# A change to a kernel

A Trainium2 kernel in raw Bass. Each change is traced through the code before it is run; then its result is given, and at the end why.

## The inputs

From the reference program:

~~~python
kernel_name = 'mk_sandwich_d2_jaxref_r8_d3a8d1'
~~~

The reference program's inputs, by name, type and shape:

~~~text
L0_attn_x: float32 [4, 512, 128]
L0_attn_norm_in_g: float32 [128]
L0_attn_norm_in_b: float32 [128]
L0_attn_Wqkv: float32 [6, 384, 128]
L0_attn_bqkv: float32 [6, 384]
L0_attn_Wo: float32 [6, 128, 128]
L0_attn_bo: float32 [6, 128]
L0_attn_ln1_g: float32 [6, 128]
L0_attn_ln1_b: float32 [6, 128]
L0_attn_ln2_g: float32 [6, 128]
L0_attn_ln2_b: float32 [6, 128]
L0_attn_W1: float32 [6, 512, 128]
L0_attn_b1: float32 [6, 512]
L0_attn_W2: float32 [6, 128, 512]
L0_attn_b2: float32 [6, 128]
L0_ffn_W_r: float32 [128, 128]
L0_ffn_W_k: float32 [128, 128]
L0_ffn_W_v: float32 [128, 128]
L0_ffn_mu_r: float32 [128]
L0_ffn_mu_k: float32 [128]
L1_attn_wq: float32 [128, 128]
L1_attn_wk: float32 [128, 128]
L1_attn_wv: float32 [128, 128]
L1_attn_wo: float32 [128, 128]
L1_attn_w_phase: float32 [128, 2]
L1_attn_carrier: float32 [16]
L1_attn_lock: float32 [16]
L1_attn_bandwidth: float32 [16]
L1_attn_active_mask: bool [16]
L1_ffn_W1: float32 [128, 32]
L1_ffn_b1: float32 [32]
L1_ffn_W2: float32 [32, 8]
L1_ffn_b2: float32 [8]
L1_ffn_Wa: float32 [8, 128, 512]
L1_ffn_Wb: float32 [8, 512, 128]
~~~

## The kernel

This version passes the check below. Parts that the changes do not touch are left out, as marked.

~~~python
from contextlib import ExitStack
import concourse.bass as bass
from concourse import mybir
P = 128
BATCH, SEQ = 4, 512
TILES = SEQ // P
HEADS, HEAD = 16, 8
GROUPS = 4
LANES = HEADS // GROUPS
PAIRS = HEADS // 2
LAYERS, HIDDEN = 6, 512
CHUNKS = HIDDEN // P
EXPERTS, ROUTER, TOP = 8, 32, 3
WINDOW = 125
QROLES = (0, 0, 0, 1, 1, 2)
KROLES = (0, 1, 2, 0, 1, 0)
ROLES = len(QROLES)
ROWS = ROLES * HEAD
MAXROW = 2 * ROWS
PARTS = 2
CONTRACT = MAXROW + PARTS
VW = HEAD + 1
EPS = 1e-5
LOG_EPS = 1e-6
NEG = -1e30
LOWEST = -3.0e38
SLOTS = HEADS
SCALE = float(1.0 / HEAD ** 0.5)
F32 = mybir.dt.float32
BF16 = mybir.dt.bfloat16
I32 = mybir.dt.int32
U32 = mybir.dt.uint32
ALU = mybir.AluOpType
ACT = mybir.ActivationFunctionType
AX = mybir.AxisListType
BQ, BK = 0, 1
BO, G1, H1, G2, H2, B2, B1 = range(7)
DCOLS = 6 + CHUNKS
class Windowed:
    keys = TILES + 1
    fills = [[(0, 0, 256, 0), (1, 128, 256, 256)], [(2, 256, 256, 0), (3, 384, 256, 256)]]
    pieces = [[(0, 0, 128, 0), (1, 0, 256, 128), (2, 128, 128, 384)],
              [(2, 256, 128, 0), (3, 256, 256, 128), (4, 384, 128, 384)]]
    widths = [512, 512]
# ... lines 45 to 51 stand in the diff
    keys = TILES
    fills = [[(0, 0, 128, 0), (1, 0, 256, 128)], [(2, 0, 384, 0)], [(3, 0, 512, 0)]]
    pieces = [[(0, 0, 512, 0)], [(1, 128, 384, 0)], [(2, 256, 256, 0), (3, 384, 128, 256)]]
    widths = [512, 384, 384]
    values = [(0, 0, 0, 512), (1, 512, 128, 384), (2, 896, 256, 256), (3, 1152, 384, 128)]
    width = 1280
    split = 1
    maxima = Windowed.maxima
    place = {}
class Unit:
    def __init__(self, n, parity, count, base=None):
        self.n = n
        self.par = parity
        self.there = not isinstance(n, int) or 0 <= n < count
    def value(self, per, k):
        return self.n * per + k
def needed(value):
    return not isinstance(value, int) or value > 0
def count(eng, value):
    return value if isinstance(value, int) else eng.to_reg(value)
def attention(nc, env, geo, full, units, loop):
    NF, NQ = len(geo.fills), len(geo.pieces)
    PF, PQ = NF * HEADS, NQ * HEADS
    COUNT = units
    KT = geo.keys
    KW = KT * P
    K0 = KW - SEQ
    ident, identb = env["ident"], env["identb"]
    state = env["state"]
    source, result = env["source"], env["result"]
    with ExitStack() as ctx:
        def sb(name, shape, dt=F32):
            return ctx.enter_context(nc.sbuf_tensor(f"{geo.__name__}_{name}", shape, dt))
        def ps(name):
            return ctx.enter_context(nc.psum_tensor(f"{geo.__name__}_{name}", [P, 512], F32))
        used = []
        def sem(name):
            used.append(ctx.enter_context(nc.semaphore(f"{geo.__name__}_{name}")))
            return used[-1]
        wqk = sb("wqk", [P, 2 * P])
        wv = sb("wv", [P, P])
        acols = sb("acols", [P, 2])
        bvb = sb("bvb", [P, P])
        wo = sb("wo", [P, P])
        xs = sb("xs", [P, 2, SEQ])
        bqs = sb("bqs", [P, 1])
        zeros = sb("zeros", [P, P])
        qf, kf = sb("qf", [P, SEQ]), sb("kf", [P, KW])
        qparts, kparts = sb("qparts", [P, 3, SEQ], BF16), sb("kparts", [P, 3, KW], BF16)
        qpack = sb("qpack", [P, PAIRS, SEQ], BF16)
        kpack = sb("kpack", [P, PAIRS, KW], BF16)
        qz = sb("qz", [P, 2, HEADS, SEQ], BF16)
        keys = sb("keys", [P, 2, PAIRS, KW], BF16)
        VALS = KT * HEADS * VW
        vals = sb("vals", [P, 2, VALS + 32])
        junk = sb("junk", [P, 2 * TILES, 512], BF16)
        mx = sb("mx", [P, 2, HEADS, TILES])
        mparts = sb("mparts", [P, TILES, PARTS, HEADS // 2], BF16)
        mrows = sb("mrows", [PARTS * HEADS // 2, SEQ], BF16)
        probs = sb("probs", [P, 2, LANES, geo.width])
        sums = sb("sums", [P, GROUPS, SEQ])
        recips = sb("recips", [P, TILES, HEADS])
        otok = sb("otok", [P, TILES, P])
        ocat = sb("ocat", [P, SEQ])
        if full:
            w1, w2 = sb("w1", [P, HIDDEN]), sb("w2", [P, CHUNKS, P])
            dcols = sb("dcols", [P, DCOLS])
            y = sb("y", [P, 2, SEQ])
            stats, mv = sb("stats", [P, TILES, 6]), sb("mv", [P, TILES, 2])
            veps, rstd = sb("veps", [P, TILES]), sb("rstd", [P, TILES])
            minus_mean, offset = sb("minus_mean", [P, TILES]), sb("offset", [P, TILES])
            ztok = sb("ztok", [P, TILES, P])
            xmid = sb("xmid", [P, SEQ])
            hid = env["rows"]
        st_ps = [ps("st0"), ps("st1")]
        fill_ps = [ps("fill0"), ps("fill1")]
        sum_ps = ps("sum")
        m0, m1, m2 = ps("m0"), ps("m1"), ps("m2")
        ready = sem("ready")
        wa_loaded, wv_loaded, wd_loaded = sem("wa_loaded"), sem("wv_loaded"), sem("wd_loaded")
        wo_loaded = sem("wo_loaded")
        x_loaded = sem("x_loaded")
        v_proj, v_ready = sem("v_proj"), sem("v_ready")
        q_proj, k_proj = sem("q_proj"), sem("k_proj")
        q_bias, q_evac, k_evac = sem("q_bias"), sem("q_evac"), sem("k_evac")
# ... lines 137 to 141 left out
        mparts_turned, mrows_ready, max_loaded = sem("mparts_turned"), sem("mrows_ready"), sem("max_loaded")
# ... lines 143 to 145 left out
        otok_turned, ocat_ready, out_proj, y_ready = (sem("otok_turned"), sem("ocat_ready"), sem("out_proj"),
                                                      sem("y_ready"))
# ... lines 148 to 151 left out
        hid_proj, hid_ready, ffn_proj = sem("hid_proj"), sem("hid_ready"), sem("ffn_proj")
        WA, WV, WD = (2, 2, 3) if full else (1, 1, 0)
        READY = 8
        NLN = 2 if full else 1
        MASKS = 2 * LANES + 1 if full else 2 * LANES
        KF = max(K0 - 1, 0)
        QD = KD = 16 * ROLES
        def vhead(par, kt, h):
            at = (kt * HEADS + h) * VW
            return vals[:, par, at:at + 32]
        def vview(par):
            return vals[:, par, 0:VALS].rearrange("p (t h c) -> p t h c", h=HEADS, c=VW)
        def layer(u):
            return u.n // BATCH
        def x_of(u):
            if isinstance(u.n, int):
                return source[:, u.n % BATCH, :]
            return source[:, bass.ds(u.n % BATCH, 1), :].rearrange("p a t -> p (a t)")
        def out_of(u):
            if isinstance(u.n, int):
                return result[:, u.n % BATCH, :]
            return result[:, bass.ds(u.n % BATCH, 1), :].rearrange("p a t -> p (a t)")
        def steps(eng, body):
            if loop is None:
                for k in range(units + LAST):
                    body(k, k % 2)
                return
            for k in range(loop[0]):
                body(k, k % 2)
            with eng.Fori(loop[0], loop[1], 2) as k:
                body(k, 0)
                body(k + 1, 1)
            for k in range(loop[1], units + LAST):
                body(k, k % 2)
        def stage_units(k, par):
            return [Unit(k - s, (par - s) % 2, COUNT) for s in range(5)]
        def sum_turn(s, c, d):
            return {5: (c, 0, 0), 7: (c, 0, 1), 9: (c, 1, 0), 10: (c, 1, 1), 13: (c, 2, 0), 14: (c, 2, 1),
                    1: (d, 3, 0), 2: (d, 3, 1)}.get(s)
        LAST = 4 if full else 3
        ctx.callback(lambda: clear(nc, used))
        block = ctx.enter_context(nc.Block())
        @block.tensor
        def _(pe):
            def scores_t(c, h, q):
                at = h * NQ + q
                if needed(c.value(PQ, at - 1)):
                    pe.wait_ge(exped, c.value(PQ, at - 1))
                if at == 0:
                    pe.wait_ge(heads_loaded, c.value(48, 48))
                    pe.wait_ge(max_loaded, c.value(32, 16))
                if h == HEADS // 2 and q == 0:
                    pe.wait_ge(max_loaded, c.value(32, 32))
                for n, (kt, q0, nq, col) in enumerate(geo.pieces[q]):
                    mm = pe.matmul(st_ps[at % 2][:, col:col + nq], keys[0:CONTRACT, c.par, h // 2, kt * P:kt * P + P],
                                   qz[0:CONTRACT, c.par, h, q0:q0 + nq], start=True, stop=True)
                mm.then_inc(st_filled, 1)
            def scores(u, h, f):
                at = h * NF + f
                if needed(u.value(PF, at - 1)):
                    pe.wait_ge(maxed, u.value(PF, at - 1))
                if at == 0:
                    pe.wait_ge(heads_loaded, u.value(48, 48))
                for i, k0, nk, col in geo.fills[f]:
                    mm = pe.matmul(fill_ps[at % 2][:, col:col + nk], qz[0:MAXROW, u.par, h, i * P:i * P + P],
                                   keys[0:MAXROW, u.par, h // 2, k0:k0 + nk], start=True, stop=True)
                mm.then_inc(filled, 1)
            def weighted(u, g, turn):
                if turn == 0:
                    pe.wait_ge(masked, u.value(GROUPS * MASKS, MASKS * (g + 1)))
                    pe.wait_ge(v_ready, u.value(1, 1))
                    if needed(u.value(GROUPS, g)):
                        pe.wait_ge(sums_ready, u.value(GROUPS, g))
                for n, (kt, col, q0, nq) in enumerate(geo.values):
                    if (n >= geo.split) != (turn == 1):
                        continue
                    for j in range(LANES):
                        mm = pe.matmul(sum_ps[32 * j:32 * j + 32, q0:q0 + nq], vhead(u.par, kt, LANES * g + j),
                                       probs[:, g % 2, j, col:col + nq], start=(n == 0),
                                       stop=True, skip_group_check=True)
                if turn == 1:
                    mm.then_inc(summed, 1)
            def turn4(bank, src, done):
# ... lines 235 to 258 stand in the diff
                mm.then_inc(mparts_turned, 1)
            def project_qk(a, b, which):
                if which == 0:
                    pe.wait_ge(wa_loaded, (layer(a) + 1) * 16 * WA)
                    pe.wait_ge(x_loaded, a.value(16, 16))
                    if b.there:
                        pe.wait_ge(v_ready, b.value(1, 1))
                else:
                    pe.wait_ge(q_evac, a.value(2, 2))
                pe.matmul(m2[:, :], wqk[:, which * P:(which + 1) * P], xs[:, a.par, :], start=True, stop=True
                          ).then_inc(q_proj if which == 0 else k_proj, 1)
            def turn_sums(d, c, i):
                bank = m1 if i % 2 else m0
                pe.wait_ge(sums_ready, d.value(GROUPS, GROUPS))
                if i == 0 and full:
                    if needed(d.value(CHUNKS, 0)):
                        pe.wait_ge(hid_ready, d.value(CHUNKS, 0))
                if i == 0 and not full:
                    if needed(d.value(1, 0)):
                        pe.wait_ge(ocat_ready, d.value(1, 0))
                if i == 1:
                    if c.there:
                        pe.wait_ge(mrows_ready, c.value(2, 2))
                    if not full and needed(d.value(1, 0)):
                        pe.wait_ge(y_ready, d.value(1, 0))
                if i >= 2:
                    pe.wait_ge(otok_ready, d.value(TILES, i - 1))
                for g in range(GROUPS):
                    mm = pe.transpose(bank[:, g * P:(g + 1) * P], sums[:, g, i * P:(i + 1) * P], ident[:, :])
                mm.then_inc(sums_turned, 1)
            def turn_otok(d):
                pe.wait_ge(otok_ready, d.value(TILES, TILES))
                turn4(m0, lambda i: otok[:, i, :], otok_turned)
            def project_out(d):
                pe.wait_ge(ocat_ready, d.value(1, 1))
                pe.wait_ge(wo_loaded, (layer(d) + 1) * 16)
                pe.matmul(m1[:, :], wo[:, :], ocat[:, :], start=True, stop=True).then_inc(out_proj, 1)
            def turn_y(d, ln):
                bank = m0 if ln == 0 else m2
                pe.wait_ge(y_ready, d.value(2, ln + 1))
                if ln == 0:
                    pe.wait_ge(ocat_ready, d.value(1, 1))
                turn4(bank, lambda i: y[:, ln, i * P:(i + 1) * P], y_turned)
            def turn_z(u, ln):
                pe.wait_ge(z_ready, u.value(2, ln + 1))
                turn4(m0 if ln == 0 else m2, lambda i: ztok[:, i, :], z_turned)
            def hidden(d, f):
                if f == 0:
                    pe.wait_ge(ln_ready, d.value(2, 1))
                    pe.wait_ge(wd_loaded, (layer(d) + 1) * 16 * WD)
                if f >= 2:
# ... lines 310 to 318 stand in the diff
                    mm.then_inc(ffn_proj, 1)
            pe.wait_ge(ready, READY)
            def first_part(s, a, b, c, d, e):
                turn = sum_turn(s, c, d)
# ... lines 323 to 343 stand in the diff
                if s == 4:
                    if d.there:
                        turn_sums(d, c, 2)
                        turn_sums(d, c, 3)
                    if e.there and full:
                        turn_z(e, 1)
                if s == 5 and d.there:
                    turn_otok(d)
                if s == 6 and d.there:
                    project_out(d)
                if s == 7:
                    if d.there and full:
                        turn_y(d, 0)
                    if a.there:
                        project_qk(a, b, 0)
                if s == 9 and a.there:
                    project_qk(a, b, 1)
                if s == 10 and d.there and full:
                    turn_z(d, 0)
                if s == 11 and d.there and full:
                    hidden(d, 0)
                    hidden(d, 1)
# ... lines 366 to 374 stand in the diff
                    place = geo.place.get(s, "first")
                    heads = geo.maxima.get(s, ()) if b.there else ()
                    if place == "first" and c.there:
                        for q in range(NQ):
                            scores_t(c, s, q)
                    if heads:
                        for f in range(NF):
                            scores(b, heads[0], f)
                    first_part(s, a, b, c, d, e)
                    if place == "middle" and c.there:
                        for q in range(NQ):
                            scores_t(c, s, q)
                    if len(heads) > 1:
                        for f in range(NF):
                            scores(b, heads[1], f)
                    second_part(s, a, b, c, d, e)
                    if place == "last" and c.there:
                        for q in range(NQ):
                            scores_t(c, s, q)
            steps(pe, step)
        @block.scalar
        def _(act):
            def exponent(c, h, q):
                at = h * NQ + q
                g, j = divmod(h, LANES)
                act.wait_ge(st_filled, c.value(PQ, at + 1))
                if j == 0 and q == 0:
                    if needed(c.value(GROUPS, g - 1)):
                        act.wait_ge(summed, c.value(GROUPS, g - 1))
                w, col = geo.widths[q], sum(geo.widths[:q])
                act.activation(probs[:, g % 2, j, col:col + w], st_ps[at % 2][:, 0:w], ACT.Exp).then_inc(exped, 1)
            def copy_sums(u, g):
                act.wait_ge(summed, u.value(GROUPS, g + 1))
                if needed(u.value(TILES, 0)):
                    act.wait_ge(sums_turned, u.value(TILES, 0))
                act.copy(sums[:, g, :], sum_ps[:, :]).then_inc(sums_ready, 1)
            def evacuate_q(a):
                act.wait_ge(q_proj, a.value(1, 1))
                act.wait_ge(wa_loaded, (layer(a) + 1) * 16 * WA)
                if full:
                    act.mul(bqs[:, :], acols[:, BQ:BQ + 1], SCALE).then_inc(q_bias, 1)
                    act.wait_ge(q_bias, a.value(1, 1))
                if needed(a.value(QD, 0)):
                    act.wait_ge(q_packed, a.value(QD, 0))
                bias = bqs[:, 0:1] if full else 0.0
                act.activation(qf[:, :], m2[:, :], ACT.Identity, bias=bias, scale=SCALE).then_inc(q_evac, 1)
                act.activation(qparts[:, 0, :], m2[:, :], ACT.Identity, bias=bias, scale=SCALE).then_inc(q_evac, 1)
            def evacuate_k(a):
                bias = acols[:, BK:BK + 1] if full else 0.0
                act.wait_ge(k_proj, a.value(1, 1))
                if needed(a.value(KD, 0)):
                    act.wait_ge(k_packed, a.value(KD, 0))
                if full:
                    act.activation(kf[:, K0 - 1:K0], zeros[:, 0:1], ACT.Identity, bias=bias)
                    act.activation(kparts[:, 0, K0 - 1:K0], zeros[:, 0:1], ACT.Identity, bias=bias)
                act.activation(kf[:, K0:KW], m2[:, :], ACT.Identity, bias=bias).then_inc(k_evac, 1)
                act.activation(kparts[:, 0, K0:KW], m2[:, :], ACT.Identity, bias=bias).then_inc(k_evac, 1)
            def copy_parts(u, half):
# ... lines 433 to 439 stand in the diff
                    act.wait_ge(out_proj, d.value(1, 0))
                act.copy(ocat[:, :], m0[:, :]).then_inc(ocat_ready, 1)
            def copy_out(d):
                act.wait_ge(out_proj, d.value(1, 1))
                act.copy(out_of(d), m1[:, :]).then_inc(y_ready, 1)
            def scale_rows(u, ln):
                act.wait_ge(offset_ready, u.value(2, ln + 1))
                if needed(u.value(2, ln)):
                    act.wait_ge(z_turned, u.value(2, ln))
                bank = m0 if ln == 0 else m2
                for i in range(TILES):
                    z = act.activation(ztok[:, i, :], bank[:, i * P:(i + 1) * P], ACT.Identity, bias=offset[:, i:i + 1],
                                       scale=rstd[:, i:i + 1])
                z.then_inc(z_ready, 1)
            def norm_out(d, ln):
                act.wait_ge(z_turned, d.value(2, ln + 1))
                gain, shift = (G1, H1) if ln == 0 else (G2, H2)
                if ln == 0:
                    if needed(d.value(2, 0)):
                        act.wait_ge(y_ready, d.value(2, 0))
                    if needed(d.value(CHUNKS, 0)):
                        act.wait_ge(hid_proj, d.value(CHUNKS, 0))
                    act.wait_ge(wd_loaded, (layer(d) + 1) * 16 * WD)
                act.activation(xmid[:, :] if ln == 0 else out_of(d), (m0 if ln == 0 else m2)[:, :], ACT.Identity,
                               bias=dcols[:, shift:shift + 1], scale=dcols[:, gain:gain + 1]).then_inc(ln_ready, 1)
            def gelu(d):
                if needed(d.value(1, 0)):
                    act.wait_ge(ffn_proj, d.value(1, 0))
                for f in range(CHUNKS):
                    act.wait_ge(hid_proj, d.value(CHUNKS, f + 1))
                    act.activation(hid[:, f, :], (m1 if f % 2 else m0)[:, :], ACT.Gelu,
                                   bias=dcols[:, B1 + f:B1 + f + 1]).then_inc(hid_ready, 1)
            act.wait_ge(ready, READY)
            def step(k, par):
                a, b, c, d, e = stage_units(k, par)
                for s in range(SLOTS):
                    if s == 5 and e.there and full:
                        norm_out(e, 1)
                    if s == 11 and d.there and full:
# ... lines 479 to 484 stand in the diff
                    turn = sum_turn(s, c, d)
                    if turn and turn[2] == 1 and turn[0].there:
                        copy_sums(turn[0], turn[1])
                    if s == 2:
                        if c.there:
                            copy_parts(c, 1)
                        if e.there and full:
                            scale_rows(e, 1)
                    if s == 5 and d.there:
                        copy_heads(d)
                    if s == 6 and d.there and not full:
                        copy_out(d)
                    if s == 8 and a.there:
                        evacuate_q(a)
                    if s == 9 and d.there and full:
# ... lines 500 to 507 stand in the diff
            def maxima(u, h, f):
                at = count(dve, u.value(PF, h * NF + f + 1))
                dve.wait_ge(ready, READY)
                dve.wait_ge(filled, at)
                for n, (i, k0, nk, col) in enumerate(geo.fills[f]):
                    tt = dve.tensor_tensor_reduce(junk[:, h % 2 * TILES + i, 0:nk], fill_ps[(h * NF + f) % 2][:, col:col + nk],
                                                  env["mask"][:, env["mask"].shape[1] - nk:], 1.0, LOWEST,
                                                  ALU.add, ALU.max, mx[:, u.par, h, i:i + 1])
                tt.then_inc(maxed, 1)
            def parts(u, half):
                H = HEADS // 2
                top = mx[:, u.par, half * H:(half + 1) * H, :].rearrange("p h i -> p i h")
                dve.wait_ge(maxed, u.value(PF, NF * H * (half + 1)))
                if needed(u.value(2, half)):
                    dve.wait_ge(mparts_turned, u.value(2, half))
                dve.tensor_scalar(mparts[:, :, 0, :], top, -1.0, None, ALU.mult).then_inc(part_step, 1)
                dve.wait_ge(part_step, u.value(2, half + 1))
                dve.scalar_tensor_tensor(out=mparts[:, :, 1, :], in0=top, scalar=-1.0, in1=mparts[:, :, 0, :],
                                         op0=ALU.mult, op1=ALU.subtract).then_inc(mparts_ready, 1)
            def take_values(b):
                dve.wait_ge(v_proj, b.value(1, 1))
                dve.wait_ge(wv_loaded, (layer(b) + 1) * 16 * WV)
                if needed((b.n - 1) * GROUPS):
                    dve.wait_ge(summed, (b.n - 1) * GROUPS)
                v = vview(b.par)
                p4 = m2[:, :].rearrange("p (t h c) -> p t h c", h=HEADS, c=HEAD)
                if full:
                    dve.tensor_scalar(v[:, 0, :, 0:HEAD], bvb[:, :].rearrange("p (h c) -> p h c", c=HEAD),
                                      env["last_row"][:, 0:1], None, ALU.mult)
                    bias = bvb[:, :].rearrange("p (o h c) -> p o h c", o=1, c=HEAD).to_broadcast([P, TILES, HEADS, HEAD])
                    dve.tensor_tensor(v[:, 1:, :, 0:HEAD], p4, bias, ALU.add).then_inc(v_ready, 1)
                else:
                    g = env["gate"][:, (b.n % BATCH) * TILES:(b.n % BATCH + 1) * TILES, :]
                    dve.tensor_copy(v[:, :, :, HEAD:VW], g.unsqueeze(3))
                    dve.tensor_tensor(v[:, :, :, 0:HEAD], p4, g.unsqueeze(3).to_broadcast([P, TILES, HEADS, HEAD]),
                                      ALU.mult).then_inc(v_ready, 1)
            def normalise_heads(d, i):
                bank = (m1 if i % 2 else m0)[:, :].rearrange("p (h c) -> p h c", c=32)
                dve.wait_ge(sums_turned, d.value(TILES, i + 1))
                if i == 0:
                    if needed(d.value(1, 0)):
                        dve.wait_ge(otok_turned, d.value(1, 0))
                dve.reciprocal(recips[:, i, :], bank[:, :, HEAD:HEAD + 1].rearrange("p h c -> p (h c)")
                               ).then_inc(recip_ready, 1)
                per = TILES * (1 if full else 2)
                if not full:
                    dve.wait_ge(recip_ready, d.value(per, 2 * i + 1))
                    dve.tensor_tensor(recips[:, i, :], recips[:, i, :], env["active"][:, :], ALU.mult
                                      ).then_inc(recip_ready, 1)
                dve.wait_ge(recip_ready, d.value(per, (i + 1) * (1 if full else 2)))
                dve.tensor_tensor(otok[:, i, :].rearrange("p (h c) -> p h c", c=HEAD), bank[:, :, 0:HEAD],
                                  recips[:, i, :].unsqueeze(2).to_broadcast([P, HEADS, HEAD]), ALU.mult
                                  ).then_inc(otok_ready, 1)
            def residual(d, ln):
                if ln == 0:
                    dve.wait_ge(out_proj, d.value(1, 1))
                    dve.wait_ge(wd_loaded, (layer(d) + 1) * 16 * WD)
                    if needed(d.value(2, 0)):
                        dve.wait_ge(y_turned, d.value(2, 0))
                    dve.scalar_tensor_tensor(out=y[:, 0, :], in0=m1[:, :], scalar=dcols[:, BO:BO + 1], in1=out_of(d),
                                             op0=ALU.add, op1=ALU.add).then_inc(y_ready, 1)
                else:
                    dve.wait_ge(ffn_proj, d.value(1, 1))
                    dve.scalar_tensor_tensor(out=y[:, 1, :], in0=m2[:, :], scalar=dcols[:, B2:B2 + 1], in1=xmid[:, :],
                                             op0=ALU.add, op1=ALU.add).then_inc(y_ready, 1)
            def normalise(d, ln):
                dve.wait_ge(y_turned, d.value(2, ln + 1))
                bank = m0 if ln == 0 else m2
                for i in range(TILES):
                    bn = dve.bn_stats(stats[:, i, :], bank[:, i * P:(i + 1) * P])
                bn.then_inc(stats_ready, 1)
                at, before = count(dve, d.value(2, ln + 1)), count(dve, d.value(2, ln))
                dve.wait_ge(ready, READY)
                dve.wait_ge(stats_ready, at)
                if needed(before):
                    dve.wait_ge(offset_ready, before)
                for i in range(TILES):
                    bn = dve.bn_aggr(mv[:, i, :], stats[:, i, :])
                bn.then_inc(mv_ready, 1)
            def rests(a, which):
# ... lines 588 to 590 left out
                else:
                    dve.wait_ge(k_evac, a.value(2, 2))
# ... lines 593 to 599 left out
            if needed(READY - 1):
# ... lines 601 to 610 left out
            def step(k, par):
                a, b, c, d, e = stage_units(k, par)
                for s in range(SLOTS):
# ... lines 614 to 623 left out
                    if b.there:
                        for h in geo.maxima.get(s, ()):
                            for f in range(NF):
                                maxima(b, h, f)
# ... lines 628 to 643 left out
        def _(pool):
# ... lines 645 to 673 left out
            def root(u, ln):
# ... lines 675 to 677 left out
                if needed(before):
# ... lines 679 to 714 left out
        def _(sp):
# ... lines 716 to 736 left out
            def load_x(a):
                if full:
                    if needed((a.n - BATCH + 1) * 2):
# ... lines 740 to 742 left out
                if needed(a.n - 1):
# ... lines 744 to 750 left out
            def pack(a):
# ... lines 752 to 754 left out
                if needed(a.value(48, 0)):
# ... lines 756 to 765 left out
            def spread(b):
# ... lines 767 to 772 left out
                if needed((b.n - 1) * PQ):
# ... lines 774 to 777 left out
                for j in range(2):
                    sp.dma_start(qz[ROWS * j:ROWS * (j + 1), b.par, j:HEADS:2, :],
                                 qpack[ROWS * j:ROWS * (j + 1), :, :]).then_inc(heads_loaded, 16)
            def load_max(u, half):
                H = HEADS // 2
                at = count(sp, u.value(2, half + 1))
                sp.wait_ge(ready, READY)
                sp.wait_ge(mrows_ready, at)
                sp.dma_start(qz[MAXROW:CONTRACT, u.par, H * half:H * (half + 1), :], mrows[:, :]).then_inc(max_loaded, 16)
# ... lines 787 to 791 left out
            def step(k, phase):
# ... lines 793 to 796 left out
                if new and phase == 0 and a.there:
                    at = count(sp, a.value(2, 0))
                    sp.wait_ge(ready, READY)
                    sp.wait_ge(k_evac, at)
# ... lines 801 to 814 left out
                if new and phase == 0 and a.there:
                    at = count(sp, a.value(1, 0))
                    sp.wait_ge(ready, READY)
                    sp.wait_ge(v_ready, at)
# ... lines 819 to 840 left out
def rows_phase(nc, env, name, src, rounds, dest, after=None):
    stream, rows = env["stream"], env["rows"]
    ident = env["ident"]
    with ExitStack() as ctx:
# ... lines 845 to 864 left out
        def _(pe):
# ... lines 866 to 870 left out
            if dest is not None:
                for b in range(BATCH):
                    if needed((rounds - 1) * BATCH + b + 1):
# ... lines 874 to 878 left out
        def _(dve):
            for r in range(rounds):
# ... lines 881 to 883 left out
                elif src is None and r > 0:
# ... lines 885 to 887 left out
                for b in range(BATCH):
                    if first_src:
                        dve.wait_ge(src_turned, b + 1)
                    elif src is not None:
                        dve.wait_ge(added, b + 1)
                    else:
                        if needed(r * BATCH):
# ... lines 895 to 917 left out
        def _(pool):
            for r in range(rounds):
                for b in range(BATCH):
                    n = r * BATCH + b + 1
                    cut = slice(b * TILES, (b + 1) * TILES)
                    if needed(n):
                        pool.wait_ge(mv_ready, n)
                    pool.tensor_scalar(veps[:, cut], mv[:, cut, 1], EPS, None, ALU.add).then_inc(veps_ready, 1)
                    if needed(n):
# ... lines 927 to 930 left out
        def _(act):
            if dest is not None:
                for b in range(BATCH):
# ... lines 934 to 937 left out
                    else:
                        act.copy(dest(b), turned_out[b][:, :]).then_inc(dest_ready, 1)
# ... lines 940 to 947 left out
def mix_phase(nc, env, src, dest):
    with ExitStack() as ctx:
# ... lines 950 to 957 left out
        diff, xr, xk = sb("diff", [P, BATCH, SEQ]), sb("xr", [P, BATCH, SEQ]), sb("xk", [P, BATCH, SEQ])
        gate, kpos, ksq = sb("gate", [P, BATCH, SEQ]), sb("kpos", [P, BATCH, SEQ]), sb("ksq", [P, BATCH, SEQ])
# ... lines 960 to 965 left out
        def _(dve):
            for b in range(BATCH):
                now, prev = src[:, b, 1:SEQ + 1], src[:, b, 0:SEQ]
# ... lines 969 to 981 left out
        def _(pe):
            for b in range(BATCH + 1):
                if b < BATCH:
                    pe.wait_ge(shifted, 2 * b + 1)
                    if needed(b - 1):
# ... lines 987 to 989 left out
                    if needed(b - 1):
# ... lines 991 to 993 left out
                if b >= 1:
                    if needed(b):
                        pe.wait_ge(squared, b)
                    if needed(b - 2):
# ... lines 998 to 1007 left out
def gate_phase(nc, env, src):
    import math
    N = BATCH * TILES
    with ExitStack() as ctx:
# ... lines 1012 to 1023 left out
        arg, turns, whole = sb("arg", [P, 2, HEADS]), sb("turns", [P, 2, HEADS]), sb("whole", [P, 2, HEADS], I32)
        wholef, trig = sb("wholef", [P, 2, HEADS]), sb("trig", [P, 2, HEADS])
        ibw, unlock = sb("ibw", [P, HEADS]), sb("unlock", [P, HEADS])
        t1, t2, win = sb("t1", [P, N, HEADS]), sb("t2", [P, N, HEADS]), sb("win", [P, N, HEADS])
# ... lines 1028 to 1052 left out
        def _(dve):
# ... lines 1054 to 1058 left out
            def per_tile(t):
                return t[:, :].unsqueeze(2).to_broadcast([P, N, HEADS])
            def per_head(t):
                return t.unsqueeze(1).to_broadcast([P, N, HEADS])
# ... lines 1063 to 1102 left out
def experts_phase(nc, env, src, dest):
    with ExitStack() as ctx:
# ... lines 1105 to 1115 left out
        wa, wb = sb("wa", [P, len(jobs), HIDDEN]), sb("wb", [P, len(jobs), CHUNKS, P])
# ... lines 1117 to 1122 left out
        hid = sb("hid", [P, 2, CHUNKS, SEQ])
# ... lines 1124 to 1128 left out
        hid_proj, hid_ready, z_proj, z_added = sem("hid_proj"), sem("hid_ready"), sem("z_proj"), sem("z_added")
# ... lines 1130 to 1142 left out
        def _(pe):
# ... lines 1144 to 1151 left out
            for n in range(len(jobs) + 1):
                if n < len(jobs):
                    pe.wait_ge(wa_loaded[n], 16)
                    for f in range(CHUNKS):
                        if n >= 1:
                            pe.wait_ge(hid_ready, CHUNKS * (n - 1) + f + 1)
                        pe.matmul(hid_ps[f][:, :], wa[:, n, f * P:(f + 1) * P], src[:, jobs[n][0], 1:SEQ + 1],
                                  start=True, stop=True).then_inc(hid_proj, 1)
                if n >= 1:
# ... lines 1161 to 1163 left out
                    for f in range(CHUNKS):
                        pe.wait_ge(hid_ready, CHUNKS * (n - 1) + f + 1)
                        mm = pe.matmul(z_ps[(n - 1) % 2][:, :], wb[:, n - 1, f, :], hid[:, (n - 1) % 2, f, :],
                                       start=(f == 0), stop=(f == CHUNKS - 1))
                    mm.then_inc(z_proj, 1)
        @block.scalar
        def _(act):
            act.wait_ge(hr_proj, 1)
            act.activation(hr[:, :], r_ps[0:ROUTER, 0:BATCH], ACT.Tanh, bias=b1[:, 0:1], scale=1.0 / SEQ
# ... lines 1173 to 1176 left out
            for n in range(len(jobs)):
                if n >= 2:
                    act.wait_ge(z_proj, n - 1)
                for f in range(CHUNKS):
                    act.wait_ge(hid_proj, CHUNKS * n + f + 1)
                    act.activation(hid[:, n % 2, f, :], hid_ps[f][:, :], ACT.Gelu_apprx_tanh).then_inc(hid_ready, 1)
        @block.vector
        def _(dve):
# ... lines 1185 to 1189 left out
            dve.tensor_reduce(pooled[:, :], src[:, :, 1:SEQ + 1], AX.X, ALU.add).then_inc(pooled_ready, 1)
# ... lines 1191 to 1204 left out
            for n, (b, r) in enumerate(jobs):
# ... lines 1206 to 1208 left out
                dve.scalar_tensor_tensor(out=dest[:, b, :], in0=z_ps[n % 2][:, :], scalar=weight[:, b, r:r + 1],
                                         in1=src[:, b, 1:SEQ + 1] if r == 0 else dest[:, b, :],
                                         op0=ALU.mult, op1=ALU.add).then_inc(z_added, 1)
def program(nc, dram, out):
    with ExitStack() as ctx:
# ... lines 1214 to 1219 left out
        feats = sb("feats", [P, BATCH, SEQ + 1])
        made = sb("made", [P, BATCH, SEQ])
        positions = sb("positions", [P, SEQ])
        norm_in, last_row = sb("norm_in", [P, 2]), sb("last_row", [P, 1])
        minus_half = sb("minus_half", [P, BATCH * TILES])
        window_mask, causal_mask = sb("window_mask", [P, 2 * P]), sb("causal_mask", [P, SEQ])
        gate, active = sb("gate", [P, BATCH * TILES, HEADS]), sb("active", [P, HEADS])
        mixw, mu = sb("mixw", [P, 3 * P]), sb("mu", [P, 2])
        w_phase, head_rows, active_int = sb("w_phase", [P, 2]), sb("head_rows", [P, 3, HEADS]), sb("active_int", [P, HEADS], I32)
# ... lines 1229 to 1261 left out
        rows_phase(nc, env, "after_layers", state, 2, lambda b: feats[:, b, 1:SEQ + 1])
        mix_phase(nc, env, feats, made)
        rows_phase(nc, env, "after_mix", made, 2, lambda b: feats[:, b, 1:SEQ + 1])
        gate_phase(nc, env, feats)
        env.update(state=None, source=feats[:, :, 1:SEQ + 1], result=made, mask=causal_mask,
                   weights={n: dram["c" + n] for n in ("wqk", "wv", "wo")})
        attention(nc, env, Causal, False, BATCH, None)
        rows_phase(nc, env, "after_attention", made, 2, lambda b: feats[:, b, 1:SEQ + 1])
        experts_phase(nc, env, feats, made)
        rows_phase(nc, env, "after_experts", made, 1, None)
def lay_out(v):
# ... lines 1273 to 1278 left out
    half = P // 2
    phase = np.arange(SEQ, dtype=np.float32)[:, None] / (
        np.float32(10000.0) ** (np.arange(half, dtype=np.float32) / np.float32(half - 1)))[None, :]
    q = np.arange(P)[:, None]
    c = np.arange(2 * P)[None, :]
    k = np.arange(SEQ)[None, :] - (SEQ - P)
    d = {
        "x": v["L0_attn_x"].reshape(BATCH * SEQ, P),
# ... lines 1287 to 1298 left out
        "w2": T(v["L0_attn_W2"]).reshape(L, CHUNKS, P, P).transpose(0, 2, 1, 3).reshape(L, P, CHUNKS * P),
        "dcols": np.concatenate([np.stack([v["L0_attn_" + n] for n in ("bo", "ln1_g", "ln1_b", "ln2_g", "ln2_b", "b2")],
                                          axis=2), v["L0_attn_b1"].reshape(L, CHUNKS, P).transpose(0, 2, 1)], axis=2),
# ... lines 1302 to 1307 left out
        "head_rows": np.broadcast_to(np.stack([v["L1_attn_carrier"], v["L1_attn_lock"], v["L1_attn_bandwidth"]])[None],
                                     (P, 3, HEADS)),
        "active_int": np.broadcast_to(v["L1_attn_active_mask"].astype(np.int32)[None], (P, HEADS)),
# ... lines 1311 to 1316 left out
        "wb": v["L1_ffn_Wb"].reshape(EXPERTS, CHUNKS, P, P).transpose(0, 2, 1, 3).reshape(EXPERTS, P, CHUNKS * P),
    }
    return {n: np.ascontiguousarray(a) for n, a in d.items()}
def kernel(**inputs):
# ... lines 1321 to 1329 left out
    out = nc.dram_tensor("out", (BATCH * SEQ, P), F32, kind="ExternalOutput").ap()
    program(nc, dram, out)
    r = _run(nc, [arrays], core_ids=[0])
    return r.results[0]["out"].reshape(BATCH, SEQ, P)
~~~

## The check

Each version is built for the chip and then run in the instruction-level simulator with its race detector on. The run must end, and the outputs must be finite and agree with the reference within bounds. A version can fail by a data race, a semaphore race, a deadlock, NaN or inf, wrong values, a read of memory that it has not written, or a refusal by the build. The simulator fills memory that was never written with NaN and refuses most reads of bytes that still belong to an earlier tile.

## Change 1, to the kernel above

~~~diff
--- before.py
+++ after.py
@@ -45,7 +45,7 @@
     values = [(0, 0, 0, 128), (1, 128, 0, 256), (2, 384, 128, 256), (3, 640, 256, 256), (4, 896, 384, 128)]
     width = 1024
     split = 3
-    maxima = {4: (0,), 5: (1,), 6: (2,), 7: (3,), 8: (4, 5), 9: (6,), 10: (7, 8), 11: (9,), 12: (10, 11), 13: (12, 13),
+    maxima = {4: (0,), 5: (1,), 6: (2,), 7: (3,), 8: (4,), 9: (5,), 10: (6, 7), 11: (8, 9), 12: (10, 11), 13: (12, 13),
               14: (14,), 15: (15,)}
     place = {0: "last", 1: "last", 2: "last", 3: "last", 4: "middle", 13: "last", 14: "last", 15: "last"}
 class Causal:
@@ -235,24 +235,28 @@
                 for i in range(TILES):
                     mm = pe.transpose(bank[:, i * P:(i + 1) * P], src(i), ident[:, :])
                 mm.then_inc(done, 1)
-            def project_v(b, e):
+            def project_v(b, c, e):
                 pe.wait_ge(wv_loaded, (layer(b) + 1) * 16 * WV)
                 pe.wait_ge(k_evac, b.value(2, 2))
                 if full and e.there:
                     pe.wait_ge(ln_ready, e.value(2, 2))
+                if c.there:
+                    pe.wait_ge(mrows_ready, c.value(2, 1))
                 for i in range(TILES):
                     mm = pe.matmul(m2[:, i * P:(i + 1) * P], xs[:, b.par, i * P:(i + 1) * P], wv[:, :],
                                    start=True, stop=True)
                 mm.then_inc(v_proj, 1)
-            def turn_parts(u, half, d):
-                bank = m1[:, :].bitcast(BF16)
+            def turn_parts(u, half, a, e):
+                bank = (m2 if half == 0 else m1)[:, :].bitcast(BF16)
                 pe.wait_ge(mparts_ready, u.value(2, half + 1))
-                if needed(u.value(2, half)):
-                    pe.wait_ge(mrows_ready, u.value(2, half))
-                if half == 0 and d.there and full:
-                    pe.wait_ge(hid_ready, d.value(CHUNKS, CHUNKS))
-                elif half == 0 and d.there:
-                    pe.wait_ge(y_ready, d.value(1, 1))
+                if half == 0 and a.there:
+                    pe.wait_ge(k_evac, a.value(2, 2))
+                elif half == 0:
+                    pe.wait_ge(v_ready, u.value(1, 1))
+                if half == 1 and e.there and full:
+                    pe.wait_ge(hid_ready, e.value(CHUNKS, CHUNKS))
+                elif half == 1 and e.there:
+                    pe.wait_ge(y_ready, e.value(1, 1))
                 for i in range(TILES):
                     mm = pe.transpose(bank[0:PARTS * HEADS // 2, i * P:(i + 1) * P],
                                       mparts[:, i, :, :].rearrange("p a h -> p (a h)"), identb[:, :])
@@ -310,9 +314,9 @@
                     pe.wait_ge(hid_ready, d.value(CHUNKS, f - 1))
                 pe.matmul((m1 if f % 2 else m0)[:, :], w1[:, f * P:(f + 1) * P], xmid[:, :], start=True, stop=True
                           ).then_inc(hid_proj, 1)
-            def second(d, f, a):
-                if f == 0 and a.there:
-                    pe.wait_ge(k_evac, a.value(2, 2))
+            def second(d, f, b):
+                if f == 0 and b.there:
+                    pe.wait_ge(mrows_ready, b.value(2, 1))
                 pe.wait_ge(hid_ready, d.value(CHUNKS, f + 1))
                 mm = pe.matmul(m2[:, :], w2[:, f, :], hid[:, f, :], start=(f == 0), stop=(f == CHUNKS - 1))
                 if f == CHUNKS - 1:
@@ -323,21 +327,23 @@
                 if turn and turn[0].there:
                     weighted(*turn)
                 if s == 6 and b.there:
-                    project_v(b, e)
+                    project_v(b, c, e)
+                if s == 12 and b.there:
+                    turn_parts(b, 0, a, e)
                 if not (full and d.there):
                     return
                 if s == 12:
                     hidden(d, 2)
                 if s == 13:
-                    second(d, 0, a)
-                    second(d, 1, a)
+                    second(d, 0, b)
+                    second(d, 1, b)
                 if s == 14:
-                    second(d, 3, a)
+                    second(d, 3, b)
             def second_part(s, a, b, c, d, e):
                 if s == 0 and e.there and full:
                     turn_y(e, 1)
                 if s == 2 and c.there:
-                    turn_parts(c, 1, d)
+                    turn_parts(c, 1, a, e)
                 if s == 3 and d.there:
                     turn_sums(d, c, 0)
                     turn_sums(d, c, 1)
@@ -366,9 +372,7 @@
                 if s == 12 and d.there and full:
                     hidden(d, 3)
                 if s == 13 and d.there and full:
-                    second(d, 2, a)
-                if s == 14 and b.there:
-                    turn_parts(b, 0, d)
+                    second(d, 2, b)
             def step(k, par):
                 a, b, c, d, e = stage_units(k, par)
                 for s in range(SLOTS):
@@ -433,7 +437,7 @@
                 act.wait_ge(mparts_turned, u.value(2, half + 1))
                 if needed(u.value(32, 16 * half)):
                     act.wait_ge(max_loaded, u.value(32, 16 * half))
-                act.copy(mrows[:, :], m1[:, :].bitcast(BF16)[0:PARTS * HEADS // 2, 0:SEQ]).then_inc(mrows_ready, 1)
+                act.copy(mrows[:, :], (m1 if half else m2)[:, :].bitcast(BF16)[0:PARTS * HEADS // 2, 0:SEQ]).then_inc(mrows_ready, 1)
             def copy_heads(d):
                 act.wait_ge(otok_turned, d.value(1, 1))
                 if needed(d.value(1, 0)):
@@ -479,6 +483,8 @@
                         norm_out(d, 0)
                     if s == 12 and d.there and full:
                         gelu(d)
+                    if s == 12 and b.there:
+                        copy_parts(b, 0)
                     if c.there:
                         for q in range(NQ):
                             exponent(c, s, q)
@@ -500,8 +506,6 @@
                         scale_rows(d, 0)
                     if s == 10 and a.there:
                         evacuate_k(a)
-                    if s == 14 and b.there:
-                        copy_parts(b, 0)
             steps(act, step)
         @block.vector
         def _(dve):
~~~

### Trace

1. The hunks in order.
   - `maxima`: the slots for heads 4 to 9 shift (shared by `Causal`).
   - `project_v`: takes `c` and waits `mrows_ready`; bank m2.
   - `turn_parts`: half 0 goes to m2 and half 1 stays in m1, with new waits on `k_evac`, `v_ready`, `hid_ready` and `y_ready`. The `mrows_ready` wait goes.
   - `second`: the `k_evac(a)` wait becomes `mrows_ready(b)`; m2.
   - `first_part` and `second_part`: `turn_parts(b, 0, a, e)` is called at s == 12, before `hidden(d, 2)`; the call at s == 14 goes.
   - `copy_parts`: source is m2 for half 0.
   - Scalar `step`: `copy_parts(b, 0)` moves from s == 14, after the exponents, to s == 12, before them.

2. `maxima`. Slots 4 to 15 now give 0, 1, 2, 3, 4, 5, (6,7), (8,9), (10,11), (12,13), 14, 15. That is sixteen heads, ascending, each once, so `u.value(PF, h * NF + f + 1)` still counts correctly. Head 7 still falls in slot 10. The Vector call of `parts(b, 0)` is in lines left out, so its slot is not judged.

3. Bank m2, in a step with all units present. `project_v(b)` at s 6 is read by `take_values`. `project_qk(a, 0)` waits `v_ready`, and `project_qk(a, 1)` waits `q_evac` at 2n+2. `turn_parts(b, 0)` waits `k_evac, a.value(2, 2)`, which counts both ScalarE reads of m2. With `a` absent, it waits `v_ready` of b, the last reader. `second(d, 0, b)` then waits `mrows_ready, b.value(2, 1)`, the copy out of m2. In the non-full geometry there is no `second`. There the next m2 writer is `project_v` of the next step, and its new `pe.wait_ge(mrows_ready, c.value(2, 1))` names the same copy. m2 closes.

4. Is an accumulation in m2 broken? The order is f = 0, 1, 2 at s 13 and f = 3 at s 14, with nothing else in m2 between. The Trainium skill's PSUM page says `first_mm` clears the bits of the whole bank in the written quadrants, and f = 0 starts afresh after the transposes. Sound.

5. Bank m1, half 1. The last m1 reader of the previous step is `gelu` f = 3 (full) or `copy_out` (non-full), on the unit now called e. The new waits are `hid_ready, e.value(CHUNKS, CHUNKS)` and `y_ready, e.value(1, 1)`. With e absent, k = 3 has c = unit 1, and the earlier m1 reader is `copy_parts(unit 0, 1)` at k = 2. Is that copy ordered once the `mrows_ready` wait is gone? At k = 2, h = 8, the tensor queue waits `max_loaded, c.value(32, 32)`. That load is issued after `sp.wait_ge(mrows_ready, at)` with at = 2. It closes through those two waits.

6. `mrows` and `mparts`. `copy_parts` waits `max_loaded, 32 * n + 16 * half`, so the previous DMA out of `mrows` is finished. `parts` waits `mparts_turned`. The increments alternate (c,1) at s 2 and (b,0) at s 12, still in counting order. All call signatures match: `project_v(b, c, e)`, four `second(.., b)` and both `turn_parts`.

7. Queue order at slot 12, windowed geometry. NQ = 2, so `scores_t(c, 12, q)` has at = 24 and 25 and waits `exped` at 23 and 24 within the unit. The 24 exponents of slots 0 to 11 supply both. The tensor queue can then reach `turn_parts(b, 0)`. ScalarE runs `gelu(d)`, whose f = 2 and 3 need `hidden(d, 2)` and `hidden(d, 3)`. Those need only `hid_ready` of f = 0 and 1, so gelu can finish, and `copy_parts(b, 0)` follows it. No cycle is visible in the printed lines.

8. The same slot for `Causal`. Its `pieces` has three entries, so NQ = 3 and PQ = 48. Its `place = {}` makes every slot "first", so the three `scores_t` precede `first_part`. Slot 12 has at = 36, 37 and 38. The wait is `pe.wait_ge(exped, c.value(PQ, at - 1))`, which needs 35, 36 and 37. Slots 0 to 11 supply exactly 36 exponents. The first two waits pass, and the third needs `exponent(c, 12, 0)`, the 37th.

9. Where does the scalar queue issue that exponent? In slot 12 it meets `if s == 12 and b.there: copy_parts(b, 0)` first, then `for q in range(NQ): exponent(c, s, q)`. `copy_parts` begins with `act.wait_ge(mparts_turned, u.value(2, half + 1))`.
   Take k = 2: c = unit 0, b = unit 1, units = BATCH = 4, so both are present. The wait is `mparts_turned` >= 3.
   The increments to 1 and 2 are unit 0's halves 0 and 1: half 0 at k = 1, s 12, and half 1 at k = 2, s 2. The third comes from `turn_parts(unit 1, 0)`, which `first_part` issues at k = 2, s 12. On the tensor queue that follows `scores_t(c, 12, 2)`.

10. The cycle: the tensor queue is stopped at `exped >= 37`; the scalar queue is stopped at `mparts_turned >= 3` before the exponent that would make 37. No other line increments either semaphore in the printed code, and each queue issues in order, so a blocked wait holds everything behind it. Is an earlier meeting possible at k = 1? There c is absent, so no `scores_t` runs and `turn_parts(unit 0, 0)` goes through. At k = 2 the cycle is met on every schedule.
   The old place does not have it: `copy_parts(b, 0)` stood after slot 14's exponents, so the exponents feeding at = 44 came first.

11. Weighing. The bank and semaphore hand-overs of m1, m2 and `mrows` close. The unseen slot of the Vector `parts` call is an open possibility only. The slot 12 cycle in `attention(nc, env, Causal, False, BATCH, None)` follows from printed lines and is independent of timing. Forecast: the windowed layers show no fault in the printed lines, then the causal attention hangs at its third step, slot 12.

Verdict before the run: it deadlocks (chance of passing: 3 in 100).

### Result

The version deadlocked.

~~~text
DeadlockException: Deadlock detected!
simulate(): machine quiescent with 25 timeline(s) still parked — deadlock:
  core 0 I-10014: parked on SemWait { wait: SyncWait { sync_type: semaphore, id: 227, ant_name: Some("Causal_filled"), wait_mode: sem_ge_imm, wait_value: Some(79), wait_reg: None }, receive_overhead_ns: 7 }
  core 0 I-10643: parked on SemWait { wait: SyncWait { sync_type: semaphore, id: 235, ant_name: Some("Causal_exped"), wait_mode: sem_ge_imm, wait_value: Some(39), wait_reg: None }, receive_overhead_ns: 35 }
  core 0 I-11050: parked on SemWait { wait: SyncWait { sync_type: semaphore, id: 232, ant_name: Some("Causal_mrows_ready"), wait_mode: sem_ge_imm, wait_value: Some(3), wait_reg: None }, receive_overhead_ns: 0 }
[cut]
~~~

## Trying a fix

Steps 9 and 10 found this. `filled` 79 is unit 1's head 10, `mrows_ready` 3 its half 0; `exped` 39, the count after head 12, likely belongs to the masks. The tensor queue's wait for 37 is in the cut. The copy must follow slot 12's exponents.

~~~diff
--- before.py
+++ after.py
@@ -484,9 +484,9 @@
                     if s == 12 and d.there and full:
                         gelu(d)
-                    if s == 12 and b.there:
-                        copy_parts(b, 0)
                     if c.there:
                         for q in range(NQ):
                             exponent(c, s, q)
+                    if s == 12 and b.there:
+                        copy_parts(b, 0)
                     turn = sum_turn(s, c, d)
                     if turn and turn[2] == 1 and turn[0].there:
~~~

Exponent (12, 0) now raises `exped` to 37 before the copy waits, so the third `scores_t` and then `turn_parts(b, 0)` can issue. The copy still precedes slot 13, where `second` needs `mrows_ready`, and the counting order is unchanged. The remaining risks are the left-out Vector slot of `parts(b, 0)` and a bank race in the causal geometry that the deadlock hid. The printed hand-overs close, so a pass is likely. Chance of passing: 86 in 100.

The patched version passed the check.

The pass confirms that exponents first at slot 12 lets both geometries run; the patched version was not run on a chip. It cures the fault. "The copy must follow slot 12's exponents" is too strong: the cycle needs only `exponent(c, 12, 0)` first. With NQ = 2 the early copy was safe, so the windowed layers give that place up. The owner of `exped` 39 was a guess at left-out lines, and the slot of `parts` was left open. That the tensor queue's wait for 37 is in the cut is inferred: the three printed parks fit the cycle, but neither of its two waits is among them.

## Why change 1 failed

The rule comes from the code. `st_ps` has two banks, so three pieces in a slot make the third `scores_t` need that same slot's first exponent, while two pieces need none of it. The old place behind slot 14's exponents protected the lines. A chip would hang too: the Trainium skill's PSUM page makes ScalarE strict FIFO, and its hang page lists unsatisfiable semaphore waits as a cause.

The trace in hindsight. The forecast was right. Steps 8 to 10 decided it.

Step 1 is loose in "the slots for heads 4 to 9 shift": only heads 5, 6 and 8 change slot (8 to 9, 9 to 10, 10 to 11). Step 2's full list is right. Step 1 is also loose in calling all four waits of `turn_parts` new: `hid_ready` and `y_ready` stood there before, for half 0 on unit d, and move to half 1 on unit e. Only `k_evac` and `v_ready` are new there.

Step 2 left the Vector `parts` slot open because its lines are left out. The patched version leaves that engine untouched and passes, which settles it in the simulator, along with the bank hand-overs of steps 3 to 6. Step 7's "Those need only" holds for the waits inside `hidden`; on the queue `hidden(d, 2)` also stands behind `turn_parts(b, 0)` with its wait on `mparts_ready`, and `hidden(d, 3)` behind the score fills of head 11. The windowed order of step 7 completed in the failing run, since the park is in the later causal attention; the patched version changes that order and passes too.

To carry over. When a blocking copy moves ahead of a loop that feeds another queue, count for each geometry how many of that loop's increments the other queue needs before it reaches the copy's producer. Here, with `scores_t` ahead of `turn_parts(b, 0)` in slot 12, two score pieces per slot are safe and three are not.
